# A change to a kernel

A Trainium2 kernel in raw Bass. Each change is traced through the code before it is run; then its result is given, and at the end why.

## The inputs

The reference program's inputs, by name, type and shape:

~~~text
L0_attn_X: float32 [8, 256, 256]
L0_attn_Wq: float32 [256, 256]
L0_attn_bq: float32 [256]
L0_attn_Wk: float32 [256, 256]
L0_attn_bk: float32 [256]
L0_attn_Wv: float32 [256, 256]
L0_attn_bv: float32 [256]
L0_attn_Wo: float32 [256, 256]
L0_attn_bo: float32 [256]
L0_ffn_gate_w: float32 [14, 256]
L0_ffn_cls_w: float32 [14, 256]
L0_ffn_extra_scale: float32 [14]
L0_ffn_extra_bias: float32 [14]
L0_ffn_wg: float32 [14, 176, 256]
L0_ffn_wu: float32 [14, 176, 256]
L0_ffn_wd: float32 [14, 256, 176]
L0_ffn_sg: float32 [352, 256]
L0_ffn_su: float32 [352, 256]
L0_ffn_sd: float32 [256, 352]
L0_c: float32 [8, 256]
L0_wmod: float32 [256, 1536]
~~~

## The kernel

This version passes the check below. Parts that the changes do not touch are left out, as marked.

~~~python
from contextlib import ExitStack
import concourse.bass as bass
import concourse.mybir as mybir
import numpy as np
F32, F32R, I32, U32 = mybir.dt.float32, mybir.dt.float32r, mybir.dt.int32, mybir.dt.uint32
ACT = mybir.ActivationFunctionType
ALU = mybir.AluOpType
AX = mybir.AxisListType
ds = bass.ds
P = 128
BATCH, SEQ, HID = 8, 256, 256
HEADS, HDIM = 16, 16
T = BATCH * SEQ
TILES = T // P
TPB = SEQ // P
KC = HID // P
EXPERTS, INTER, SHARED = 14, 176, 352
# ... lines 18 to 27 left out
PARTS = 3 * HDIM
STACK = PARTS + 2
ROWS_OF = 64
PAIRS = HEADS // 2
STACKS = 4
LEAD = 23
MOVED = 6 * 16
# ... lines 35 to 42 left out
SHARED_ROWS = [P, P, SHARED - 2 * P]
X_CHUNKS = ((0, 2), (2, 4), (4, 8), (8, 16))
X_CHUNK_OF = (0, 1, 2, 2, 3, 3, 3, 3)
def adaln_block(nc, x_d, bqk_d, wq_d, wk_d, wv_d, bv_d, wo_d, bo_d, route_d, escale_d, ebias_d,
# ... lines 47 to 54 left out
    def flag(name):
        return ctx.enter_context(nc.semaphore(name))
    with ctx:
# ... lines 58 to 79 left out
        stacks = [sb1(f"{side}st{i}", [P, PAIRS, SEQ], F32R) for i in range(STACKS - 1) for side in "qk"]
        with nc.sbuf_tensor("wmod", [P, KC, 6 * HID], F32) as wmod:
            pass
        stacks += [sb1(f"{side}st{STACKS - 1}", [P, PAIRS, SEQ], F32R) for side in "qk"]
        qst, kst = stacks[0::2], stacks[1::2]
        probs = sb1("probs", [P, 8, TPB, SEQ])
        vst = [sb1(f"vst{i}", [P, TPB, HEADS, 32]) for i in range(3)]
# ... lines 87 to 100 left out
        hT = [sb1(f"hT{i}", [P, KC, SEQ]) for i in range(2)]
        qk_hi = sb1("qk_hi", [P, 4, SEQ], F32R)
        qk_lo = sb1("qk_lo", [P, 4, SEQ], F32R)
        mx = [sb1(f"mx{i}", [P, TPB, HEADS]) for i in range(2)]
        mrow = sb1("mrow", [HEADS, 2, SEQ], F32R)
        OT = sb1("OT", [P, 4, SEQ])
        rs = sb1("rs", [P, TPB, HEADS])
        On = sb1("On", [P, TPB, HID])
        OnT = sb1("OnT", [P, KC, SEQ])
        att = sb1("att", [P, TPB, HID])
        other_hi = OT[:].bitcast(F32R)
        other_lo = probs[:, 6:8].rearrange("p j t q -> p (j t) q").bitcast(F32R)
        head_q = probs[:, 0]
        head_k = (probs[:, 1], probs[:, 2])
# ... lines 115 to 140 left out
        before = sb2("before", [P, EXPERTS + 1, EXPERTS])
# ... lines 142 to 157 left out
        tokf = sb2("tokf", [P, BLOCKS])
        tok = sb2("tok", [P, BLOCKS], U32)
        dest = sb2("dest", [P, BLOCKS], U32)
        wsel = sb2("wsel", [P, 2, TILES])
        diag = h2[:].rearrange("p t (c i) -> p t c i", c=2)
        picked = wgu[:].rearrange("p k e n -> p (k e n)")[:, 0:TILES * 2 * HID].rearrange("p (c t d) -> p c t d", t=TILES, c=2)
        phase2.close()
# ... lines 165 to 171 stand in the diff
            half = (h2Ta, h2Tb)[tokens.start // (T // 2)]
            return half[:, k, tokens.start % (T // 2):(tokens.stop - 1) % (T // 2) + 1]
        x_in = [flag(f"x_in{q}") for q in range(4)]
        bias_in = flag("bias_in")
        ct_in, wmod_in, wmod_rows_in, bqk_in = flag("ct_in"), flag("wmod_in"), flag("wmod_rows_in"), flag("bqk_in")
        shared_w_in, sgu_in = flag("shared_w_in"), flag("sgu_in")
        wq_in, wk_in, wv_in, wo_in = flag("wq_in"), flag("wk_in"), flag("wv_in"), flag("wo_in")
# ... lines 179 to 181 left out
        keys_set, vst_set = flag("keys_set"), flag("vst_set")
# ... lines 183 to 188 left out
        siluc_step = flag("siluc_step")
        ps_mod, ps_cols = flag("ps_mod"), flag("ps_cols")
        mod_raw, floor_step, modr_done, cols_done = flag("mod_raw"), flag("floor_step"), flag("modr_done"), flag("cols_done")
        mod_stored = flag("mod_stored")
        modb_in = [flag(f"modb_in{i}") for i in range(2)]
        z1_done = flag("z1_done")
        psT, psQ, psK, psV = flag("psT"), flag("psQ"), flag("psK"), flag("psV")
# ... lines 196 to 202 stand in the diff
        mrow_in = flag("mrow_in")
        psS, exp_done = flag("psS"), flag("exp_done")
        psPV, pv_evac = flag("psPV"), flag("pv_evac")
        psOT, rs_done, on_done = flag("psOT"), flag("rs_done"), flag("on_done")
        psOnT, onT_evac = flag("psOnT"), flag("onT_evac")
        psWo, wo_evac = flag("psWo"), flag("wo_evac")
        ga_done, x1_done = flag("ga_done"), flag("x1_done")
# ... lines 210 to 229 left out
        LAST = BATCH - 1
        def after(eng, done, n):
            if n > 0:
                eng.wait_ge(done, n)
        def move_part(eng, stack, split, i, done):
            for e in range(2):
                row = ROWS_OF * e + i
# ... lines 237 to 246 stand in the diff
        def split_of(b):
            return (other_hi, other_lo) if b == 1 else (qk_hi[:], qk_lo[:])
        def mod_part(p):
            return slice(32 * p, 32 * p + BATCH)
        def m_bank(b):
            return C if b == 0 else A
        def first_head(i):
            return i // PAIRS, (0, 2, 4, 6, 1, 3, 5, 7)[i % PAIRS]
        def maxima_at(step):
            pair = step // 2
            first = HEADS + sum(FIRST_MAXIMA[:pair])
            if pair < len(FIRST_MAXIMA):
                return tuple(range(first, first + FIRST_MAXIMA[pair]))
            return tuple(range(min(step + LEAD, BATCH * HEADS), min(step + LEAD + 2, BATCH * HEADS)))
        def gate_times_up(eng, j):
            c, m = j // 3, j % 3
            rows = SHARED_ROWS[m]
            eng.wait_ge(gu_evac, HEAD + 2 * (j + 1))
            if j > 0:
                eng.wait_ge(sg_mul, j)
            eng.tensor_tensor(sgT[c % 2][0:rows, m, :], sgT[c % 2][0:rows, m, :], sup[j % 2][0:rows, :], ALU.mult
                              ).then_inc(sg_mul, 1)
        def blocks(eng, body):
# ... lines 270 to 273 left out
        def _(sp):
# ... lines 275 to 289 left out
            def move_q_hi(b):
                after(sp, psS, HEADS * (b - STACKS + 1))
                if b == STACKS - 1:
                    sp.wait_ge(ps_mod, 1)
                sp.wait_ge(q_hi, 2 * (b + 1))
                for i in (1, 2):
                    move_part(sp, qst[b % STACKS], split_of(b)[0][:, 0:2], i, moved_q[b % STACKS])
            def move_q_lo(b):
                sp.wait_ge(q_lo, 2 * (b + 1))
                move_part(sp, qst[b % STACKS], split_of(b)[1][:, 0:2], 0, moved_q[b % STACKS])
            def move_k_hi(b):
                after(sp, psS, HEADS * (b - STACKS + 1))
                sp.wait_ge(keys_set, max(3, min(b + 1, STACKS)))
                sp.wait_ge(k_hi, 2 * (b + 1))
                for i in (0, 1):
                    move_part(sp, kst[b % STACKS], split_of(b)[0][:, 2:4], i, moved_k[b % STACKS])
            def move_k_lo(b):
                sp.wait_ge(k_lo, 2 * (b + 1))
                move_part(sp, kst[b % STACKS], split_of(b)[1][:, 2:4], 2, moved_k[b % STACKS])
            def move_queries(b):
                move_q_hi(b)
                move_q_lo(b)
            def move_keys(b):
                move_k_hi(b)
                move_k_lo(b)
            def place_maxima(b):
                for done, part in ((m_hi, 0), (m_lo, 1)) if b > 0 else ((m_lo, 1),):
                    sp.wait_ge(done, b + 1)
                    sp.dma_start(qst[b % STACKS][PARTS + part:ROWS_OF + PARTS + part + 1:ROWS_OF].bitcast(F32),
                                 mrow[:, part, :].bitcast(F32)).then_inc(mrow_in, 16)
            def load_rows(b):
                after(sp, x1_done, b - 1)
                sp.dma_start(mod3[:, b:b + 1].rearrange("p b m d -> p (b m d)"), mod_scr[b:b + 1, 0:3 * HID].to_broadcast(
                    (P, 3 * HID))).then_inc(modb_in[b % 2], 16)
                sp.dma_start(gates[:, b:b + 1].rearrange("p b d -> p (b d)"), mod_scr[b:b + 1, 3 * HID:4 * HID].to_broadcast(
                    (P, HID))).then_inc(modb_in[b % 2], 16)
            def store_h2(b):
                sp.wait_ge(h2_done, b + 1)
# ... lines 328 to 340 stand in the diff
                if b == LAST:
                    sp.wait_ge(psS, HEADS * LAST)
                    sp.dma_start(sgu[:], sgu_d.rearrange("(k p) n -> p k n", p=P)).then_inc(sgu_in, 16)
                    for done in range(LAST - 2):
# ... lines 345 to 359 stand in the diff
                    sp.dma_start(route_w[:], route_d.rearrange("(k p) n -> p k n", p=P)).then_inc(shared_w_in, 16)
                    for m, rows in enumerate(SHARED_ROWS):
                        sp.dma_start(sd[0:rows, m, :], sd_d[m * P:m * P + rows, :]).then_inc(shared_w_in, 16)
            load_rows(LAST)
            store_h2(LAST - 2)
            sp.wait_ge(x1_done, BATCH)
# ... lines 366 to 374 left out
            for q, (first, last) in enumerate(PICKS):
                for choice in range(2):
                    at = 1 + choice * T
                    sp.dma_start(picked[:, choice, first:last, :],
                                 chosen[at + first * P:at + last * P, :].rearrange("(t p) d -> p t d", p=P)).then_inc(picked_in[q], 16)
        @block.tensor
        def _(pe):
            for f in ahead:
                pe.sem_inc(f, HEAD)
            def modulation_columns():
                for n in range(2 * KC):
                    for k in range(KC):
                        mm = pe.matmul(C[:, n * BATCH:(n + 1) * BATCH], wmod[:, k, n * P:(n + 1) * P], siluc[:, k, :],
                                       start=(k == 0), stop=(k == KC - 1))
                mm.then_inc(ps_cols, 1)
            def modulation_rows():
                for k in range(KC):
                    for p in range(4):
                        mm = pe.matmul(C[mod_part(p), 0:HID], siluc[:, k, :], wmod[:, k, (p + 2) * HID:(p + 3) * HID],
                                       start=(k == 0), stop=(k == KC - 1), tile_position=(0, 32 * p))
                mm.then_inc(ps_mod, 1)
            def turn_tokens(b, out):
                pe.wait_ge(z1_done, (b + 1) * 2)
                for t in range(TPB):
                    for k in range(KC):
                        mm = pe.transpose(out[:, k * SEQ + t * P:k * SEQ + t * P + P], z1[:, t, k * P:k * P + P], ident[:])
                mm.then_inc(psT, 1)
            def project(b, w, out, c):
                for k in range(KC):
                    mm = pe.matmul(out[:, c * SEQ:(c + 1) * SEQ], w[:, k, c * P:c * P + P], hT[b % 2][:, k, :],
                                   start=(k == 0), stop=(k == KC - 1))
                return mm
            def project_q(b, tiles=(0, 1)):
                pe.wait_ge(hT_done, (b + 1) * 2)
                after(pe, q_lo, 2 * b)
                if b >= 3:
                    pe.wait_ge(m_lo, b - 1)
                for c in tiles:
                    mm = project(b, wq, A, c)
                if 1 in tiles:
                    mm.then_inc(psQ, 1)
            def project_k(b, tiles=(0, 1)):
                pe.wait_ge(hT_done, (b + 1) * 2)
                after(pe, k_lo, 2 * b)
                for c in tiles:
                    mm = project(b, wk, B, c)
                if 1 in tiles:
                    mm.then_inc(psK, 1)
# ... lines 423 to 426 left out
                                       start=(k == 0), stop=(k == KC - 1))
                mm.then_inc(psV, 1)
            def project_heads(w, out, done):
                for c in range(2):
                    for k in range(KC):
                        mm = pe.matmul(out[:, c * SEQ:(c + 1) * SEQ],
# ... lines 433 to 448 stand in the diff
                    if h == 0:
                        in_stack(pe, moved_q, b)
                        in_stack(pe, moved_k, b)
                    after(pe, max_done, b * HEADS + h - 1)
                rows = slice(ROWS_OF * e, ROWS_OF * e + PARTS)
                mm = pe.matmul(SM[e][:, qt * SEQ:(qt + 1) * SEQ], qst[b % STACKS][rows, pair, qt * P:qt * P + P],
                               kst[b % STACKS][rows, pair, :], start=True, stop=True)
                if qt == TPB - 1:
                    mm.then_inc(psMax, 1)
            def max_unit(m):
                max_half(m // HEADS, m % HEADS, 0)
                max_half(m // HEADS, m % HEADS, 1)
            def turn_maxima(b):
                pe.wait_ge(max_done, (b + 1) * HEADS)
                for qt in range(TPB):
                    mm = pe.transpose(m_bank(b)[0:HEADS, qt * P:(qt + 1) * P], mx[b % 2][:, qt, :], ident[:])
                mm.then_inc(psM, 1)
            def score_half(b, h, kt):
                e, pair = h % 2, h // 2
                if kt == 0:
                    if h == 0:
                        in_stack(pe, moved_q, b)
                        in_stack(pe, moved_k, b)
                        pe.wait_ge(mrow_in, 32 * (b + 1))
                    after(pe, exp_done, b * HEADS + h - 1)
                rows = slice(ROWS_OF * e, ROWS_OF * e + STACK)
                mm = pe.matmul(ST[e][:, kt * SEQ:(kt + 1) * SEQ], kst[b % STACKS][rows, pair, kt * P:kt * P + P],
                               qst[b % STACKS][rows, pair, :], start=True, stop=True)
                if kt == TPB - 1:
                    mm.then_inc(psS, 1)
            def weigh(b, g):
                if g == 0:
                    pe.wait_ge(v_done, max(2, b + 1))
                if g % 2 == 0:
                    after(pe, pv_evac, 2 * b + g // 2)
                pe.wait_ge(exp_done, b * HEADS + 4 * g + 4)
                for kt in range(TPB):
                    for j in range(4):
                        mm = pe.matmul(PV[32 * j:32 * j + 32, (g % 2) * SEQ:(g % 2 + 1) * SEQ],
# ... lines 488 to 490 left out
            def turn_output(b):
                pe.wait_ge(pv_evac, (b + 1) * 2)
                after(pe, wo_evac, b)
# ... lines 494 to 496 left out
                for qt, out in enumerate((C, A)):
                    for g in range(4):
                        mm = pe.transpose(out[:, g * P:(g + 1) * P], OT[:, g, qt * P:qt * P + P], ident[:])
                    mm.then_inc(psOT, 1)
            def turn_back(b):
                pe.wait_ge(on_done, (b + 1) * 2)
                for t in range(TPB):
                    for k in range(KC):
                        mm = pe.transpose(C[:, k * SEQ + t * P:k * SEQ + t * P + P], On[:, t, k * P:k * P + P], ident[:])
                mm.then_inc(psOnT, 1)
            def project_out(b):
                pe.wait_ge(onT_evac, b + 1)
                for t in range(TPB):
                    for k in range(KC):
                        mm = pe.matmul(C[:, t * HID:(t + 1) * HID], OnT[:, k, t * P:t * P + P], wo[:, k, :],
                                       start=(k == 0), stop=(k == KC - 1))
                mm.then_inc(psWo, 1)
            def turn_second(b):
                pe.wait_ge(h2_done, b + 1)
                if b == 0:
                    pe.wait_ge(max_done, BATCH * HEADS)
                else:
                    pe.wait_ge(h2T_done, b)
                for k in range(KC):
                    for t in range(TPB):
                        mm = pe.transpose(SM[0][:, k * SEQ + t * P:k * SEQ + t * P + P], h2[:, b * TPB + t, k * P:k * P + P], ident[:])
                mm.then_inc(psT2, 1)
            def router(b):
# ... lines 525 to 527 left out
                after(pe, r_evac, b)
                for t in range(TPB):
                    at = (b * TPB + t) * P
                    for k in range(KC):
                        mm = pe.matmul(SM[1][:, t * 2 * EXPERTS:(t + 1) * 2 * EXPERTS], h2T(k, slice(at, at + P)),
# ... lines 533 to 539 left out
            modulation_columns()
            turn_tokens(0, B)
            for _ in range(BRIDGE):
                pe.transpose(A[:, 0:P], ident[:], ident[:])
            pe.wait_ge(hT_done, 2)
            pe.wait_ge(wk_in, 16)
            project_heads(head_wk, ST[1], psHeadK)
# ... lines 547 to 570 stand in the diff
                    turn_tokens(2, C)
                    pe.wait_ge(v_done, 1)
                    project_v(1, PV)
                    project_q(2)
                    project_k(2)
                if h == 2:
                    pe.wait_ge(k_lo, 6)
# ... lines 578 to 581 left out
                if h == 5:
                    pe.wait_ge(v_done, 3)
                    turn_tokens(3, B)
                if h == 6:
                    weigh(0, 0)
                if h == 9:
                    project_k(3)
# ... lines 589 to 594 left out
                if h == 15:
                    project_q(3)
            for b in range(BATCH):
                for h in range(HEADS):
                    if h % 2 == 0:
                        ahead_of = maxima_at(b * HEADS + h)
                        beside = ahead_of[0:len(ahead_of) // 2 * 2][0:2]
                        for i in range(2):
                            for kt in range(TPB):
                                for m in beside[i:i + 1]:
                                    max_half(m // HEADS, m % HEADS, kt)
# ... lines 606 to 614 left out
                    if h == 0 and b + 3 < BATCH:
                        pe.wait_ge(k_lo, 2 * (b + 3))
                        pe.wait_ge(v_done, b + 2)
                        turn_tokens(b + 3, B)
                    if h == 0:
                        weigh(b - 1, 3)
                    if h == 2 and b + 3 < BATCH:
                        project_k(b + 3)
# ... lines 623 to 631 left out
                    if h == 10 and b + 1 < BATCH:
                        after(pe, on_done, 2 * b)
# ... lines 634 to 642 left out
                    if h == 14 and b + 3 < BATCH:
                        project_q(b + 3)
# ... lines 645 to 649 left out
                    if b == LAST:
                        if h in (0, 3, 7, 12):
                            turn_second((0, 3, 7, 12).index(h) + 2)
                        if h in (2, 5, 9, 13):
                            router((2, 5, 9, 13).index(h) + 2)
            weigh(LAST, 3)
            def gate_up(j, sides=(0, 1)):
                c, m = j // 3, j % 3
                rows = SHARED_ROWS[m]
# ... lines 659 to 661 left out
                elif j == 0:
                    pe.wait_ge(exp_done, BATCH * HEADS)
# ... lines 664 to 668 left out
                for side in sides:
                    at = side * SHARED + m * P
                    for k in range(KC):
                        mm = pe.matmul(GATE_UP[j % 2][side][0:rows, :], sgu[:, k, at:at + rows],
                                       h2T(k, slice(c * CHUNK, (c + 1) * CHUNK)), start=(k == 0), stop=(k == KC - 1))
                if 1 in sides:
                    mm.then_inc(ps_gu, 1)
            def down(c):
# ... lines 677 to 680 left out
                for half in range(2):
                    pe.wait_ge(z_evac, HEAD + 2 * (c - 1) + half + 1)
                    for t in range(2):
                        tok = (2 * half + t) * P
                        for m, rows in enumerate(SHARED_ROWS):
                            mm = pe.matmul(DOWN[half][:, t * HID:(t + 1) * HID], sgT[c % 2][0:rows, m, tok:tok + P],
                                           sd[0:rows, m, :], start=(m == 0), stop=(m == 2))
# ... lines 688 to 777 left out
            def weigh_rows(t):
                at = t % 2 * HID
                for choice in range(2):
                    mm = pe.matmul(bank[t // 2 % 4][:, at:at + HID], diag[:, t, choice, :], picked[:, choice, t, :],
                                   start=(choice == 0), stop=(choice == 1))
                mm.then_inc(psSum, 1)
            for q, (first, last) in enumerate(PICKS):
                pe.wait_ge(picked_in[q], 32)
                for t in range(first, last):
                    after(pe, result_done, t - 7)
                    weigh_rows(t)
        @block.scalar
        def _(act):
# ... lines 791 to 796 left out
            act.wait_ge(cols_done, 3)
            def modulate(b, turned):
                act.wait_ge(psT, b + 1)
                after(act, psV, b - 1)
                for k in range(KC):
                    act.activation(hT[b % 2][:, k, :], turned[:, k * SEQ:(k + 1) * SEQ], ACT.Identity,
                                   bias=sa[:, k, b:b + 1], scale=ca1[:, k, b:b + 1]).then_inc(hT_done, 1)
            def keep_q_hi(b):
                split_free(act, moved_q, b)
                act.wait_ge(psQ, b + 1)
                for c in range(2):
                    act.activation(split_of(b)[0][:, c, :], A[:, c * SEQ:(c + 1) * SEQ], ACT.Identity,
                                   bias=bqk[:, c:c + 1]).then_inc(q_hi, 1)
            def keep_k_hi(b):
                split_free(act, moved_k, b)
                act.wait_ge(psK, b + 1)
                for c in range(2):
                    act.activation(split_of(b)[0][:, 2 + c, :], B[:, c * SEQ:(c + 1) * SEQ], ACT.Identity,
                                   bias=bqk[:, 2 + c:3 + c]).then_inc(k_hi, 1)
            def keep_m_hi(b):
                after(act, mrow_in, 32 * b)
                act.wait_ge(psM, b + 1)
                act.activation(mrow[:, 0, :], m_bank(b)[0:HEADS, 0:SEQ], ACT.Copy, scale=-1.0).then_inc(m_hi, 1)
            def exponential(b, h):
                g, j = h // 4, h % 4
                act.wait_ge(psS, b * HEADS + (h + 1))
                if j == 0:
                    after(act, psPV, b * 4 + (g - 1))
                act.activation(probs[:, (g % 2) * 4 + j], ST[h % 2][:], ACT.Exp).then_inc(exp_done, 1)
            def keep_weighed(b, half):
                act.wait_ge(psPV, b * 4 + (2 * half + 2))
                after(act, psOT, b * 2)
                act.activation(OT[:, 2 * half:2 * half + 2, :], PV[:], ACT.Copy).then_inc(pv_evac, 1)
            def keep_turned_output(b):
                act.wait_ge(psOnT, b + 1)
                after(act, psWo, b)
                act.activation(OnT[:], C[:], ACT.Copy).then_inc(onT_evac, 1)
            def keep_modulation_rows():
                act.wait_ge(ps_mod, 1)
                for p in range(4):
                    mm = act.activation(modr[mod_part(p)], C[mod_part(p), 0:HID], ACT.Copy)
# ... lines 838 to 843 left out
                               head_w.rearrange("p k (c r d) -> p (k c) d r", c=2, d=HDIM), ACT.Copy).then_inc(w_turned, 1)
            act.dma_start(wv[:], wv_d.rearrange("(k p) n -> p k n", p=P)).then_inc(wv_in, 16)
            act.dma_start(wo[:], wo_d.rearrange("(k p) n -> p k n", p=P)).then_inc(wo_in, 16)
            act.wait_ge(psHeadQ, 1)
            for e in range(2):
                act.activation(head_q[:, e, :], ST[0][:, e * SEQ:(e + 1) * SEQ], ACT.Identity,
                               bias=bqk[:, 4 + e:5 + e]).then_inc(head_q_done, 1)
# ... lines 851 to 860 stand in the diff
                    exponential(b, h)
                    if b == 0:
                        if h == 1:
                            modulate(2, C)
                            keep_q_hi(2)
                            keep_k_hi(2)
                        if h == 5:
# ... lines 868 to 876 left out
                        if h == 15:
                            keep_q_hi(3)
# ... lines 879 to 891 left out
                    if h == 15 and b + 3 < BATCH:
                        keep_q_hi(b + 3)
            keep_weighed(LAST, 1)
            def keep_gate_up(j):
                c, m = j // 3, j % 3
                rows = SHARED_ROWS[m]
# ... lines 898 to 900 left out
                act.activation(sgT[c % 2][0:rows, m, :], GATE_UP[j % 2][0][0:rows, :], ACT.Silu).then_inc(gu_evac, 1)
                if j >= 2:
                    act.wait_ge(sg_mul, j - 1)
                act.activation(sup[j % 2][0:rows, :], GATE_UP[j % 2][1][0:rows, :], ACT.Copy).then_inc(gu_evac, 1)
# ... lines 905 to 950 left out
        def _(dve):
            for i in range(2):
                dve.memset(kst[i][:].bitcast(F32), 1.0).then_inc(keys_set, 1)
            def statistics(b):
                tiles = range(b * TPB, (b + 1) * TPB)
                dve.wait_ge(x_in[X_CHUNK_OF[b]], 16)
                for t in tiles:
                    dve.bn_stats(stats[:, t, :], x[:, t, :]).then_inc(stat_step, 1)
                dve.wait_ge(stat_step, 4 * b + 2)
                for t in tiles:
# ... lines 961 to 969 left out
            def normalise(b):
                dve.wait_ge(rstd_done, b + 1)
                after(dve, psT, b)
                for t in range(TPB):
                    at = b * TPB + t
                    dve.tensor_scalar(z1[:, t, :], x[:, at, :], mv[:, at, 0:1], rstd[:, at:at + 1],
                                      ALU.subtract, ALU.mult).then_inc(z1_done, 1)
            def modulation_columns():
                dve.wait_ge(ps_cols, 1)
                dve.tensor_copy(sa[:].rearrange("p k b -> p (k b)"), C[:, 0:KC * BATCH]).then_inc(cols_done, 1)
                dve.tensor_scalar(ca1[:].rearrange("p k b -> p (k b)"), C[:, KC * BATCH:2 * KC * BATCH], 1.0, None,
                                  ALU.add).then_inc(cols_done, 1)
                dve.wait_ge(bqk_in, 16)
                dve.tensor_scalar(bqk[:, 0:6].rearrange("p (s e) -> p s e", e=2)[:, 0::2, :],
                                  bqk[:, 0:6].rearrange("p (s e) -> p s e", e=2)[:, 0::2, :], HDIM ** -0.5, None, ALU.mult
                                  ).then_inc(cols_done, 1)
            def gate_rows(n):
                p = 3 * n
                g, sign, away = modr[mod_part(p)], sgn[mod_part(p)], minus[mod_part(p)]
                dve.wait_ge(mod_raw, 1)
                dve.tensor_scalar(sign, g, 0.0, 2.0, ALU.is_ge, ALU.mult).then_inc(floor_step, 1)
                dve.tensor_scalar(away, g, -1.0, 0.25, ALU.mult, ALU.max).then_inc(floor_step, 1)
                dve.wait_ge(floor_step, 3 * n + 2)
                dve.tensor_tensor(g, g, away, ALU.max).then_inc(floor_step, 1)
                dve.wait_ge(floor_step, 3 * n + 3)
                dve.scalar_tensor_tensor(out=g, in0=sign, scalar=-1.0, in1=g, op0=ALU.add, op1=ALU.mult
                                         ).then_inc(modr_done, 1)
                if n == 1:
                    dve.tensor_scalar(modr[mod_part(2)], modr[mod_part(2)], 1.0, None, ALU.add).then_inc(modr_done, 1)
            def keep_q_lo(b):
                dve.wait_ge(q_hi, 2 * (b + 1))
                split_free(dve, moved_q, b)
                for c in range(2):
                    dve.scalar_tensor_tensor(out=split_of(b)[1][:, c, :], in0=A[:, c * SEQ:(c + 1) * SEQ], scalar=bqk[:, c:c + 1],
                                             in1=split_of(b)[0][:, c, :].bitcast(F32), op0=ALU.add, op1=ALU.subtract).then_inc(q_lo, 1)
            def keep_k_lo(b):
                dve.wait_ge(k_hi, 2 * (b + 1))
                split_free(dve, moved_k, b)
                for c in range(2):
                    dve.scalar_tensor_tensor(out=split_of(b)[1][:, 2 + c, :], in0=B[:, c * SEQ:(c + 1) * SEQ], scalar=bqk[:, 2 + c:3 + c],
                                             in1=split_of(b)[0][:, 2 + c, :].bitcast(F32), op0=ALU.add, op1=ALU.subtract).then_inc(k_lo, 1)
            def keep_v(b, out):
                dve.wait_ge(psV, b + 1)
                after(dve, psPV, 4 * (b - 2))
                dve.tensor_tensor(vst[b % 3][:, :, :, 0:HDIM], out[:].rearrange("p (t h d) -> p t h d", t=TPB, h=HEADS),
                                  bvb[:].rearrange("p (o h d) -> p o h d", o=1, h=HEADS).to_broadcast((P, TPB, HEADS, HDIM)),
                                  ALU.add).then_inc(v_done, 1)
            def max_unit(m):
                b, h = m // HEADS, m % HEADS
                e, pair = h % 2, h // 2
                if h == 0:
                    after(dve, psM, b - 1)
                dve.wait_ge(psMax, m + 1)
                at = PAIRS * e + pair
                dve.tensor_reduce(mx[b % 2][:, :, at], SM[e][:].rearrange("p (t k) -> p t k", t=TPB),
                                  AX.X, ALU.max).then_inc(max_done, 1)
            def halves():
                dve.wait_ge(ident_done, 1)
                dve.tensor_reduce(half[:], ident[:].rearrange("p (g z d) -> p z g d", z=2, d=HDIM), AX.XY, ALU.add
                                  ).then_inc(half_done, 1)
                dve.wait_ge(bqk_in, 16)
                dve.wait_ge(half_done, 1)
                for z in range(2):
                    dve.tensor_scalar(half_bk[:, z, :], bqk[:, 6:8], half[:, z:z + 1], None, ALU.mult).then_inc(half_done, 1)
            def keep_head_k():
                dve.wait_ge(psHeadK, 1)
                dve.wait_ge(half_done, 3)
                for e in range(2):
                    for z in range(2):
                        dve.tensor_scalar(head_k[z][:, e, :], ST[1][:, e * SEQ:(e + 1) * SEQ], half[:, z:z + 1],
                                          half_bk[:, z, e:e + 1], ALU.mult, ALU.add).then_inc(head_k_done, 1)
            def first_max_unit(i):
# ... lines 1042 to 1048 stand in the diff
                after(dve, mrow_in, 32 * b)
                dve.scalar_tensor_tensor(out=mrow[:, 1, :], in0=m_bank(b)[0:HEADS, 0:SEQ], scalar=-1.0, in1=mrow[:, 0, :].bitcast(F32),
                                         op0=ALU.mult, op1=ALU.subtract).then_inc(m_lo, 1)
            def statistics2(b):
                dve.wait_ge(x1_done, b + 1)
                first, last = b * TPB, (b + 1) * TPB
                for t in range(first, last):
# ... lines 1056 to 1064 left out
            def weighed_by_sum(b, qt):
                dve.wait_ge(psOT, b * 2 + (qt + 1))
                heads = (C, A)[qt][:].rearrange("p (h d) -> p h d", h=HEADS)
                dve.reciprocal(rs[:, qt, :], heads[:, :, HDIM]).then_inc(rs_done, 1)
                dve.wait_ge(rs_done, b * 2 + (qt + 1))
                if qt == 0:
                    after(dve, psOnT, b)
                dve.tensor_tensor(On[:, qt, :].rearrange("p (h d) -> p h d", h=HEADS), heads[:, :, 0:HDIM],
                                  rs[:, qt, :].rearrange("p (h o) -> p h o", o=1).to_broadcast((P, HEADS, HDIM)),
                                  ALU.mult).then_inc(on_done, 1)
            def keep_attention(b):
                dve.wait_ge(psWo, b + 1)
                after(dve, x1_done, b)
                dve.tensor_tensor(att[:], C[:].rearrange("p (t d) -> p t d", t=TPB),
                                  bob[:].rearrange("p (o d) -> p o d", o=1).to_broadcast((P, TPB, HID)), ALU.add
                                  ).then_inc(wo_evac, 1)
            def residual(b):
# ... lines 1082 to 1085 left out
                tiles = x[:, b * TPB:(b + 1) * TPB, :]
                dve.tensor_tensor(tiles, att[:], tiles, ALU.add).then_inc(x1_done, 1)
            def modulate2(b):
                tiles = h2[:, b * TPB:(b + 1) * TPB, :]
                dve.wait_ge(z2_done, TPB * (b + 1))
                dve.wait_ge(h2_done, b)
                dve.tensor_tensor(tiles, tiles, mod3[:, b:b + 1, 2, :].to_broadcast((P, TPB, HID)), ALU.mult).then_inc(h2_step, 1)
                dve.wait_ge(h2_step, b + 1)
                dve.tensor_tensor(tiles, tiles, mod3[:, b:b + 1, 1, :].to_broadcast((P, TPB, HID)), ALU.add).then_inc(h2_done, 1)
            def keep_turned(b):
                dve.wait_ge(psT2, b + 1)
                dve.tensor_copy(h2T(slice(0, KC), slice(b * SEQ, (b + 1) * SEQ)), SM[0][:].rearrange("p (k t) -> p k t", k=KC)).then_inc(h2T_done, 1)
            def keep_logits(b):
                dve.wait_ge(ps_r, b + 1)
                dve.tensor_copy(lg[:, b * TPB:(b + 1) * TPB, :], SM[1][:, 0:TPB * 2 * EXPERTS].rearrange("p (t e) -> p t e", t=TPB)
                                ).then_inc(r_evac, 1)
            halves()
            normalise(0)
            modulation_columns()
            statistics(1)
            normalise(1)
            statistics(2)
# ... lines 1108 to 1133 stand in the diff
                            statistics(4)
                        if h == 11:
                            keep_k_lo(3)
                        if h == 12:
                            keep_m_lo(1)
                        if h == 14:
                            statistics(5)
                        continue
                    if h == 0 and 1 <= b and b + 2 < BATCH:
                        keep_q_lo(b + 2)
                    if h == 3 and 2 <= b:
                        statistics2(b - 2)
                    if h in (5, 6) and b >= 1:
                        weighed_by_sum(b - 1, h - 5)
                    if h == 7 and b + 3 < BATCH:
                        keep_k_lo(b + 3)
                    if h == 10 and b + 2 < BATCH:
# ... lines 1151 to 1158 stand in the diff
                        keep_attention(b - 1)
                    if b == LAST - 1:
                        if h in (12, 14):
                            keep_turned(h // 2 - 6)
                        if h in (13, 15):
                            keep_logits(h // 2 - 6)
                    if b == LAST:
                        if h in (1, 3, 8, 12):
                            keep_turned((1, 3, 8, 12).index(h) + 2)
                        if h in (2, 6, 9, 13):
                            keep_logits((2, 6, 9, 13).index(h) + 2)
# ... lines 1170 to 1180 left out
            for qt in range(TPB):
                weighed_by_sum(LAST, qt)
# ... lines 1183 to 1196 left out
            def rows(v):
# ... lines 1198 to 1206 left out
            step(dve.tensor_reduce(c1[0][:], logit, AX.X, ALU.max))
            step(dve.tensor_tensor(logit, logit, rows(c1[0]), ALU.subtract))
            dve.wait_ge(route_exp, 1)
            step(dve.tensor_reduce(c1[1][:], prob, AX.X, ALU.add))
            step(dve.reciprocal(c1[2][:], c1[1][:]))
            step(dve.tensor_tensor(prob, prob, rows(c1[2]), ALU.mult))
# ... lines 1213 to 1216 left out
            for onehot in (first_of, second_of):
                step(dve.tensor_reduce(c1[3][:], biased, AX.X, ALU.max))
                step(dve.tensor_tensor(tie, biased, rows(c1[3]), ALU.is_equal))
                step(dve.tensor_tensor(tie, tie, cols(iotaf[:]), ALU.mult))
                step(dve.tensor_reduce(c1[4][:], tie, AX.X, ALU.max))
                step(dve.tensor_tensor(onehot, tie, rows(c1[4]), ALU.is_equal))
                if onehot is first_of:
# ... lines 1224 to 1233 left out
            step(dve.tensor_reduce(cend[:], ends, AX.X, ALU.add))
            step(dve.tensor_scalar(blk[:, 2, :], cend[:, 0:EXPERTS], float(P), None, ALU.mult))
            step(dve.tensor_tensor(prob, COUNTS[:, 0:TILES * EXPERTS].rearrange("p (t e) -> p t e", e=EXPERTS), cols(blk[:, 2, :]), ALU.add))
            for choice, onehot in enumerate((first_of, second_of)):
                step(dve.tensor_tensor(tie, onehot, prob, ALU.mult))
                step(dve.tensor_reduce(slotf[:, choice, :], tie, AX.X, ALU.add))
# ... lines 1240 to 1258 left out
            step(dve.tensor_reduce(eidf[:], bcmp[:], AX.X, ALU.add))
# ... lines 1260 to 1268 left out
            for choice, onehot in enumerate((first_of, second_of)):
                step(dve.tensor_tensor(tie, onehot, weight, ALU.mult))
                step(dve.tensor_reduce(wsel[:, choice, :], tie, AX.X, ALU.add))
# ... lines 1272 to 1287 left out
            def add_shared(b):
                tiles = x[:, ds(b * TPB, TPB), :]
                dve.wait_ge(sum_step, b * 2 + 1)
                dve.tensor_tensor(tiles, tiles, zsh[:, ds(b * TPB, TPB), :], ALU.add).then_inc(sum_step, 1)
            product(0, 0)
            def body(n, r, left, batch):
# ... lines 1294 to 1299 left out
                if batch is not None and r == 1:
                    gate_shared(batch)
                if batch is not None and r == 3:
# ... lines 1303 to 1318 left out
        def _(pool):
# ... lines 1320 to 1324 left out
            def deviation(b):
                pool.wait_ge(stat_step, 4 * (b + 1))
                tiles = slice(b * TPB, (b + 1) * TPB)
                pool.tensor_scalar(rstd[:, tiles], mv[:, tiles, 1], EPS, None, ALU.add).then_inc(rstd_step, 1)
                pool.wait_ge(rstd_step, b + 1)
                pool.tensor_tensor(rstd[:, tiles], rstd[:, tiles], neghalf[:, tiles], ALU.pow).then_inc(rstd_done, 1)
# ... lines 1331 to 1335 left out
                                       ALU.subtract, ALU.mult).then_inc(z1_done, 1)
            for i in range(3):
                pool.memset(vst[i][:], 1.0).then_inc(vst_set, 1)
            pool.wait_ge(neghalf_set, 1)
            deviation(0)
            deviation(1)
            pool.memset(kst[2][:].bitcast(F32), 1.0).then_inc(keys_set, 1)
# ... lines 1343 to 1352 stand in the diff
            def residual(b):
                pool.wait_ge(modb_in[b % 2], (b // 2 + 1) * 32)
                pool.wait_ge(wo_evac, b + 1)
                pool.tensor_tensor(att[:], att[:], mod3[:, b:b + 1, 0, :].to_broadcast((P, TPB, HID)), ALU.mult
                                   ).then_inc(ga_done, 1)
                pool.wait_ge(ga_done, b + 1)
                tiles = x[:, b * TPB:(b + 1) * TPB, :]
                pool.tensor_tensor(tiles, att[:], tiles, ALU.add).then_inc(x1_done, 1)
            def deviation2(b):
                tiles = slice(b * TPB, (b + 1) * TPB)
                pool.wait_ge(stat2_step, 4 * (b + 1))
                pool.tensor_scalar(rstd[:, tiles], mv[:, tiles, 1], EPS, None, ALU.add).then_inc(rstd2_done, 1)
                pool.wait_ge(rstd2_done, 2 * b + 1)
                pool.tensor_tensor(rstd[:, tiles], rstd[:, tiles], neghalf[:, tiles], ALU.pow).then_inc(rstd2_done, 1)
# ... lines 1367 to 1371 left out
            def modulate2(b):
                tiles = h2[:, b * TPB:(b + 1) * TPB, :]
                pool.wait_ge(z2_done, TPB * (b + 1))
                pool.tensor_tensor(tiles, tiles, mod3[:, b:b + 1, 2, :].to_broadcast((P, TPB, HID)), ALU.mult
                                   ).then_inc(h2_step, 1)
                pool.wait_ge(h2_step, b + 1)
                pool.tensor_tensor(tiles, tiles, mod3[:, b:b + 1, 1, :].to_broadcast((P, TPB, HID)), ALU.add
# ... lines 1379 to 1430 left out
def kernel(**inputs):
# ... lines 1432 to 1440 left out
    return result.results[0]["out"].reshape(BATCH, SEQ, HID)
# ... lines 1442 to 1461 left out
~~~

## The check

Each version is built for the chip and then run in the instruction-level simulator with its race detector on. The run must end, and the outputs must be finite and agree with the reference within bounds. A version can fail by a data race, a semaphore race, a deadlock, NaN or inf, wrong values, a read of memory that it has not written, or a refusal by the build. The simulator fills memory that was never written with NaN and refuses most reads of bytes that still belong to an earlier tile.

## Change 1, to the kernel above

~~~diff
--- before.py
+++ after.py
@@ -165,7 +165,7 @@
         bank = [ctx.enter_context(nc.psum_tensor(f"bank{i}", [P, 512], F32)) for i in range(8)]
         ST, SM, PV = bank[0:2], bank[2:4], bank[4]
         A, B, C = bank[5], bank[6], bank[7]
-        UNITS = (SM[0], SM[1], PV)
+        UNITS = SM + ST
         GATE_UP, DOWN, COUNTS, TABLE = (bank[0:2], (PV, B)), (A, C), bank[2], bank[3]
         ROWS, GU, PROD, OUT = bank[0:2], bank[2:4], bank[4:6], bank[6:8]
         def h2T(k, tokens):
@@ -196,7 +196,7 @@
         hT_done = flag("hT_done")
         q_hi, q_lo, k_hi, k_lo, v_done = flag("q_hi"), flag("q_lo"), flag("k_hi"), flag("k_lo"), flag("v_done")
         moved_q, moved_k = ([flag(f"moved_{side}{i}") for i in range(STACKS)] for side in "qk")
-        pool_moved, half_done, psHeadQ, psHeadK = flag("pool_moved"), flag("half_done"), flag("psHeadQ"), flag("psHeadK")
+        half_done, psHeadQ, psHeadK = flag("half_done"), flag("psHeadQ"), flag("psHeadK")
         head_q_done, head_k_done = flag("head_q_done"), flag("head_k_done")
         psMax, max_done = flag("psMax"), flag("max_done")
         psM, m_hi, m_lo = flag("psM"), flag("m_hi"), flag("m_lo")
@@ -237,10 +237,7 @@
                 eng.dma_start(stack[row:row + 3 * HDIM - 2:3].bitcast(F32),
                               split[:, e, :].bitcast(F32)).then_inc(done, 16)
         def in_stack(eng, moved, b):
-            by_pool = 4 * 16 if moved is moved_k and b % STACKS == 1 else 0
-            eng.wait_ge(moved[b % STACKS], MOVED * (b // STACKS + 1) - by_pool)
-            if by_pool and b < STACKS:
-                eng.wait_ge(pool_moved, by_pool)
+            eng.wait_ge(moved[b % STACKS], MOVED * (b // STACKS + 1))
         def split_free(eng, moved, b):
             if b >= 2:
                 in_stack(eng, moved, 0 if b == 2 else b - 1)
@@ -328,13 +325,12 @@
                 rows = h2_rows[b * SEQ:(b + 1) * SEQ, :].rearrange("(t p) d -> p t d", p=P)
                 sp.dma_start(rows[:, :, 0:HID], h2[:, b * TPB:(b + 1) * TPB, :]).then_inc(h2_out, 16)
                 sp.dma_start(rows[:, :, HID:2 * HID], gates[:, b:b + 1, :].to_broadcast((P, TPB, HID))).then_inc(h2_out, 16)
-            move_q_hi(0)
-            move_k_hi(0)
+            move_queries(0)
+            move_keys(0)
+            move_q_hi(1)
             place_maxima(0)
-            move_q_lo(0)
-            move_k_lo(0)
-            move_queries(1)
-            move_k_lo(1)
+            move_q_lo(1)
+            move_keys(1)
             move_queries(2)
             move_keys(2)
             for b in range(BATCH):
@@ -345,15 +341,16 @@
                         store_h2(done)
                 if 1 <= b and b + 2 < BATCH:
                     move_queries(b + 2)
+                if b >= 2:
+                    load_rows(b - 1)
+                if b + 3 < BATCH:
+                    move_keys(b + 3)
                 if b == 1:
                     sp.wait_ge(modr_done, 3)
                     for p in range(4):
                         sp.dma_start(mod_scr[:, p * HID:(p + 1) * HID], modr[mod_part(p)]).then_inc(mod_stored, 16)
                     sp.wait_ge(mod_stored, 16 * 4)
-                if b >= 1:
-                    load_rows(b - 1)
-                if b + 3 < BATCH:
-                    move_keys(b + 3)
+                    load_rows(0)
                 if b + 1 < BATCH:
                     place_maxima(b + 1)
                 if b == 0:
@@ -433,16 +430,18 @@
                                        w[:, k, c * P:(c + 1) * P], hT[0][:, k, :],
                                        start=(k == 0), stop=(k == KC - 1))
                 mm.then_inc(done, 1)
-            def first_max_unit(i):
-                e, pair = first_head(i)
-                pe.wait_ge(head_q_done, e + 1)
-                after(pe, head_k_done, (1, 2, 3, 4)[i // 4])
+            def first_maxima(i):
+                e = first_head(i)[0]
+                pe.wait_ge(head_q_done, 1 if i == 0 else 2)
+                pe.wait_ge(head_k_done, 2 if i == 0 else 4)
                 after(pe, max_done, i - 2)
-                rows = slice(32 * (pair // 2), 32 * (pair // 2) + 32)
                 for qt in range(TPB):
-                    mm = pe.matmul(UNITS[i % 3][:, qt * SEQ:(qt + 1) * SEQ], head_q[rows, e, qt * P:(qt + 1) * P],
-                                   head_k[pair % 2][rows, e, :], start=True, stop=True, tile_position=(32 * (pair // 2), 0))
-                mm.then_inc(psMax, 1)
+                    for n in (i, i + 1):
+                        pair = first_head(n)[1]
+                        rows = slice(32 * (pair // 2), 32 * (pair // 2) + 32)
+                        mm = pe.matmul(UNITS[n % 4][:, qt * SEQ:(qt + 1) * SEQ], head_q[rows, e, qt * P:(qt + 1) * P],
+                                       head_k[pair % 2][rows, e, :], start=True, stop=True, tile_position=(32 * (pair // 2), 0))
+                mm.then_inc(psMax, 2)
             def max_half(b, h, qt):
                 e, pair = h % 2, h // 2
                 if qt == 0:
@@ -547,24 +546,26 @@
             pe.wait_ge(wq_scaled, 1)
             project_heads(head_wq, ST[0], psHeadQ)
             pe.wait_ge(w_turned, 2)
-            for i in range(HEADS):
-                if i == 0:
-                    project_q(0, tiles=(0,))
-                if i == 4:
-                    project_q(0, tiles=(1,))
-                if i == 8:
-                    project_k(0, tiles=(0,))
-                if i == 12:
-                    project_k(0, tiles=(1,))
-                    pe.wait_ge(cols_done, 3)
-                    turn_tokens(1, C)
-                first_max_unit(i)
+            project_q(0)
+            first_maxima(0)
+            project_k(0, tiles=(0,))
+            first_maxima(2)
+            project_k(0, tiles=(1,))
+            first_maxima(4)
+            pe.wait_ge(cols_done, 3)
+            turn_tokens(1, C)
+            first_maxima(6)
+            first_maxima(8)
+            project_q(1, tiles=(0,))
+            first_maxima(10)
+            project_q(1, tiles=(1,))
+            first_maxima(12)
+            first_maxima(14)
             pe.wait_ge(hT_done, 4)
             turn_maxima(0)
+            project_k(1)
             pe.wait_ge(wv_in, 16)
             project_v(0, PV)
-            project_q(1)
-            project_k(1)
             def beside_first_slot(h):
                 if h == 0:
                     pe.wait_ge(m_lo, 1)
@@ -851,10 +852,10 @@
             keep_q_hi(0)
             keep_k_hi(0)
             modulate(1, C)
+            keep_q_hi(1)
             keep_m_hi(0)
             act.wait_ge(m_hi, 1)
             act.dma_start(qst[0][PARTS:ROWS_OF + PARTS + 1:ROWS_OF].bitcast(F32), mrow[:, 0, :].bitcast(F32)).then_inc(mrow_in, 16)
-            keep_q_hi(1)
             keep_k_hi(1)
             for b in range(BATCH):
                 for h in range(HEADS):
@@ -1042,7 +1043,7 @@
                 e, pair = first_head(i)
                 at = PAIRS * e + pair
                 dve.wait_ge(psMax, i + 1)
-                dve.tensor_reduce(mx[0][:, :, at], UNITS[i % 3][:].rearrange("p (t k) -> p t k", t=TPB), AX.X, ALU.max
+                dve.tensor_reduce(mx[0][:, :, at], UNITS[i % 4][:].rearrange("p (t k) -> p t k", t=TPB), AX.X, ALU.max
                                   ).then_inc(max_done, 1)
             def keep_m_lo(b):
                 dve.wait_ge(m_hi, b + 1)
@@ -1108,26 +1109,29 @@
             keep_head_k()
             statistics(3)
             for i in range(HEADS):
+                if i == 4:
+                    keep_q_lo(0)
+                if i == 8:
+                    keep_k_lo(0)
                 first_max_unit(i)
             keep_m_lo(0)
-            keep_q_lo(0)
-            keep_k_lo(0)
+            keep_q_lo(1)
+            keep_k_lo(1)
             dve.wait_ge(bias_in, 16 * 4)
             dve.wait_ge(vst_set, 3)
             keep_v(0, PV)
-            keep_q_lo(1)
-            keep_k_lo(1)
             for b in range(BATCH):
                 for h in range(HEADS):
                     if (b, h) == (0, 1):
                         keep_v(1, PV)
                         keep_q_lo(2)
-                        keep_k_lo(2)
                     ahead_of = maxima_at(b * HEADS + h - h % 2)
                     alone = len(ahead_of) == 1
                     for m in (() if alone else ahead_of[0:1]) if h % 2 == 0 else ahead_of[0 if alone else 1:]:
                         max_unit(m)
                     if b == 0:
+                        if h == 1:
+                            keep_k_lo(2)
                         if h == 3:
                             keep_v(2, B)
                         if h == 8:
@@ -1151,8 +1155,8 @@
                         keep_v(b + 2, B)
                     if h == 11 and b + 1 < BATCH:
                         keep_m_lo(b + 1)
-                    if h in (1, 2) and b == 1:
-                        gate_rows(h - 1)
+                    if h in (4, 8) and b == 1:
+                        gate_rows((4, 8).index(h))
                     if h == 12 and b + 5 < BATCH:
                         statistics(b + 5)
                     if h == 14 and 1 <= b < LAST:
@@ -1343,10 +1347,6 @@
             deviation(2)
             normalise(2)
             deviation(3)
-            pool.wait_ge(keys_set, 3)
-            pool.wait_ge(k_hi, 4)
-            for i in (0, 1):
-                move_part(pool, kst[1], other_hi[:, 2:4], i, pool_moved)
             normalise(3)
             pool.wait_ge(ps_mod, 1)
             pool.memset(kst[STACKS - 1][:].bitcast(F32), 1.0).then_inc(keys_set, 1)
~~~

### Trace

1. Inventory in diff order.
 - `UNITS` becomes `SM + ST`, banks 2, 3, 0, 1; `PV` leaves it.
 - Semaphore `pool_moved` goes.
 - `in_stack` waits the full 96 per use of a stack.
 - SP prologue: both halves of batch 0, then `move_q_hi(1)`, `place_maxima(0)`, `move_q_lo(1)`, `move_keys(1)`.
 - SP loop: at b = 1 `move_keys(4)` precedes the `modr` store and `load_rows(0)`.
 - PE: `first_maxima(i)` does two units, increments `psMax` by 2.
 - PE prologue: projections of batches 0 and 1 among the maxima.
 - ACT: `keep_q_hi(1)` moves before `keep_m_hi(0)`.
 - DVE: modulus 4; `keep_q_lo(0)`, `keep_k_lo(0)` inside the loop; batch 1 lows before `keep_v(0, PV)`; `keep_k_lo(2)` after the maxima of slot 1; `gate_rows` at h = 4, 8.
 - Pool: two waits and four DMAs on `pool_moved` go.

2. Units, first trips. i = 0: n = 0, 1 have e = 0, pairs 0 and 2, banks SM[0], SM[1]. Reads are `head_q[rows, 0]` and `head_k[0]`; `head_q_done >= 1` covers e = 0, `head_k_done >= 2` covers z = 0, 1 of e = 0. i = 2: pairs 4, 6 go to ST[0], ST[1], which held the head projections. Could PE overwrite them before evacuation? The waits are `head_q_done >= 2` and `head_k_done >= 4`, exactly all reads of ST[0] by ACT and ST[1] by DVE.

3. Reuse. i = 4 writes SM again after `max_done >= 2`; i = 6 writes ST after `max_done >= 4`; i = 14 writes ST after 12, meaning units 0 to 11 are read, and its banks last held 10, 11. At i = 8, e turns to 1, with n = 9 also e = 1; all four head_k copies are there by then. DVE reads `UNITS[i % 4]`, the same mapping.

4. Adjacent matmuls sit in different row tiles. May two of them write one bank together? Within a call, n and n+1 have different banks, and each bank sees one row tile for both qt. A later row tile touches it only after the DVE read. The Trainium skill's TensorE page says matmuls complete in program order, so the increment on n = i + 1, qt = 1 covers both units.

5. `then_inc(psMax, 2)`: DVE waits 1 and 2 both open at 2, ... 15 and 16 at 16. The later `max_unit` waits from 17, so the total still matches. Is an engine increment of 2 legal? The overview's quick reference says compute semaphores go by 1; `pe.sem_inc(f, HEAD)` is a separate instruction and does not settle it. The printed material shows no builder check that refuses 2, so this stays a residual risk.

6. ST after the prologue: `score_half(0, 0, 0)` and h = 1 have no positive `exp_done` wait. Units 14, 15 are in ST. `turn_maxima(0)` earlier on PE waits `max_done >= 16`, so their reads are over. SM for unit 16 is covered likewise. `project_v(0, PV)` no longer meets a unit in PV.

7. Banks A, B, C. `project_q(0)` fills A, `psQ` = 1. ACT reads A, then DVE `keep_q_lo(0)` after `q_hi >= 2`. `project_q(1, (0,))` waits `hT_done >= 4` and `q_lo >= 2`, then overwrites A. `turn_maxima(0)` writes C (`m_bank(0)`), after `hT_done >= 4`, so `modulate(1, C)` has read it. `project_k(1)` waits `k_lo >= 2` before B.

8. Cycle test of the prologue. DVE units 0 to 3 need only `first_maxima(0)`, `(2)`. Then `keep_q_lo(0)` needs ACT `keep_q_hi(0)`, which needs `psQ` 1, already issued. `keep_k_lo(0)` before unit 8 needs `psK` 1, issued before `first_maxima(4)`. PE at `project_q(1)` has needed `max_done >= 6`, and q_lo 2 precedes unit 4 on DVE. ACT `modulate(1, C)` needs `psT` 2, from `turn_tokens(1, C)` ahead of `first_maxima(6)`. ACT `keep_q_hi(1)` needs `psQ` 2, before `first_maxima(12)`; PE needs nothing further from ACT. No cycle.

9. Aliases. `keep_q_hi(1)` now writes `OT` while first maxima run; these read `head_q`, `head_k` in probs 0, 1, 2 only. `keep_q_lo(1)` writes probs 6, k writes probs 7, after unit 15. Are those rewritten by `exponential` at heads 6, 7 before SP has moved them? The batch 1 maximum, unit 16, runs on PE from step 0 and `in_stack(pe, moved_q, 1)`, `moved_k` wait 96 each; psS 7 is later on PE. Aliases of the head weights are left out, but their reads precede `psQ` on PE.

10. Counts of `moved_k[1]`: hi is 2 parts × 2 e × 16 = 64, lo 32, sum 96; batch 5 makes 192. `in_stack` waits 96 and 192. Four hi DMAs for batch 1 now come from `move_keys(1)`, which waits `keys_set >= 3` and `k_hi >= 4`, the same two guards that pool had.

11. SP prologue: `q_lo` 2, `k_lo` 2 come from DVE before unit 8; `q_hi` 4 from ACT; `m_lo` 1 after unit 15; `q_lo` 4 follows it; `k_hi`, `k_lo` 4 need `psK` 2, which PE issues without SP's stack moves. `keys_set` third increment is pool's `kst[2]` memset, now not behind any new wait. Pool's fourth follows `ps_mod`, and only raises a value already at 3: z1, made by DVE after its memsets, feeds PE first.

12. SP at b = 1: `move_queries(3)`; `move_keys(4)` waits `psS >= 16`, `k_hi` 10, `k_lo` 10 (DVE h = 7). PE's unit 48 at h = 8 needs stack 3, keys moved at b = 0 and queries just before. Then `modr_done >= 3` from DVE h = 8, `load_rows(0)`, `place_maxima(2)` with `m_lo` 3 from DVE h = 11. Pool `residual(0)` waits `modb_in[0] >= 32`, so late rows only delay it. For b ≥ 2 the order is as before.

13. DVE slot 1 of batch 0: `keep_k_lo(2)` follows the slot's maxima. PE waits `k_lo >= 6` in `beside_first_slot(2)`, while that pair's maxima are issued from the pair's slots; lines 606 to 614 are left out. The printed order gives DVE all it needs before slot 2. `gate_rows` indices are 0 and 1, with `floor_step` 2, 3, 5, 6 unchanged.

14. Weighing: the riskiest new access is the maxima written into ST, closed at the start by `pe.wait_ge(head_k_done, 2 if i == 0 else 4)` with its head_q twin, and at the end by `turn_maxima`'s `max_done` wait. Residual risk lies in the increment of 2 and in hidden issue lines. The forecast is a pass.

Verdict before the run: it passes the check (chance of passing: 82 in 100).

### Result

The version passed the check. It also gave the right result on a Trainium2 chip.

## Why change 1 passed

A near version failed with a data race:

~~~text
PsumBankConflict: PSUM bank conflict (core 0): PE WRITE(bank0) and the earlier Activation READ(bank0) both use PSUM bank 0, partitions 0-31, and nothing orders them: the earlier instruction is Activation instruction #12 and engine PE is only synchronized with Activation instructions through #11.
Prior Instruction I-4902 : ACT Activation out=[dt.float32@probs_set+256:[[4096, 128], [1, 256]]] in=[dt.float32@bank0_set+256:[[512, 128], [1, 256]], dt.float32@bqk_set+5:[[8, 128], [1, 1]], 1, 0] func=ActivationFunctionType.Identity  update:S[head_q_done]++1
[cut]
~~~

From that version to this one:

~~~diff
--- before.py
+++ after.py
@@ -433,6 +433,6 @@
             def first_maxima(i):
                 e = first_head(i)[0]
-                pe.wait_ge(head_q_done, e + 1)
-                after(pe, head_k_done, (1, 2, 3, 4)[i // 4])
+                pe.wait_ge(head_q_done, 1 if i == 0 else 2)
+                pe.wait_ge(head_k_done, 2 if i == 0 else 4)
                 after(pe, max_done, i - 2)
                 for qt in range(TPB):
~~~

The easiest place to break is the widened rotation `UNITS = SM + ST`. Units 2 and 3 now write `ST[0]` and `ST[1]`, the banks that hold the head projections until ACT and DVE have read them. `max_done` gives no cover there, because `first_maxima(2)` calls `after(pe, max_done, 0)`, which waits for nothing.

The cover is `pe.wait_ge(head_q_done, 1 if i == 0 else 2)` and `pe.wait_ge(head_k_done, 2 if i == 0 else 4)`. ACT reads `ST[0]` twice and DVE reads `ST[1]` four times, so 2 and 4 mean that every read is finished.

In the near version `e + 1` is 1 at i = 2, and `head_k_done` is awaited only to 1. The message names the ACT read of `bank0_set+256` that updates `head_q_done`: the e = 1 copy out of `ST[0]`. PE was synchronized only through #11, one activation short. The PE write is likely unit 2; its id is not printed. By the same code the last three of the four DVE reads of `ST[1]` were unprotected too, a pair this message does not show.

The deciding rule, from the message and also from the PSUM skill page, is that two engines on one bank and the same partitions must be ordered; the skill page adds that this holds even at other columns. Later reuse is held by `after(pe, max_done, i - 2)`, and batch 0's scores by the wait for all 16 maxima in `turn_maxima(0)`.

The trace in hindsight. The forecast was right. Step 2 decided it: it asked whether PE could overwrite `ST` before evacuation, and closed that with waits of 2 and 4, which recount as two ACT reads and four DVE reads.

Step 8's "PE needs nothing further from ACT" holds only within the prologue it tests: after it, `score_half(0, 0, 0)` still waits `mrow_in` at 32, of which 16 come from ACT's DMA after `m_hi`. That DMA waits for nothing later on PE, so no cycle arises.

Step 9's claim that unit 16 runs from step 0 rests on `FIRST_MAXIMA`, whose value is not printed, and step 13 rests on left-out issue lines. The pass settles step 5's doubt about `then_inc(psMax, 2)` for the build, and the chip run gave the right result with it.

To carry over. When a PSUM rotation takes in banks that hold an earlier result, count every read of that result on each engine, and make the first write into each bank wait for the full count, not only for the slice that the new matmul consumes.
